# A change to a kernel

A Trainium2 kernel in Tile for eight cores. Each change is traced through the code before it is run; then its result is given, and at the end why.

## The reference

~~~python
import numpy as np
import jax
import jax.numpy as jnp
def _softmax(x, axis=-1):
    return jax.nn.softmax(x, axis=axis)
def _gelu(x):
    return jax.nn.gelu(x, approximate=True)
def _silu(x):
    return jax.nn.silu(x)
def _sigmoid(x):
    return jax.nn.sigmoid(x)
def _layernorm(x, axis=-1, eps=1e-05):
    m = jnp.mean(x, axis=axis, keepdims=True)
    v = jnp.var(x, axis=axis, keepdims=True)
    return (x - m) / jnp.sqrt(v + eps)
def _scatter_add(tgt, idx, src, axis=0):
    return tgt.at[idx].add(src)
def _segment_sum(src, seg, n):
    return jax.ops.segment_sum(src, seg, n)
kernel_name = 'mk_sandwich_d1_jaxref_r8_5503b9'
def setup_float32(seed: int=0):
    np.random.seed(seed)
    _w = jnp.asarray
    def _L0_attn_setup():
        import jax, jax.numpy as jnp
        import numpy as np
        from jax import lax
        BLOCK_LEN = 128
        NEG_INF = -1000000000.0
        key = jax.random.key(0)
        ks = jax.random.split(key, 8)
        N, L, Dm = (2, 1024, 512)
        W, H, dh = (128, 16, 64)
        s = lambda fan: 1.0 / np.sqrt(fan)
        return {'inputs': jax.random.normal(ks[0], (N, L, Dm), jnp.float32), 'conv_w': jax.random.normal(ks[1], (3, Dm, 3 * W), jnp.float32) * s(3 * Dm), 'conv_b': jnp.zeros((3 * W,), jnp.float32), 'wq': jax.random.normal(ks[2], (W, H, dh), jnp.float32) * s(W), 'bq': jnp.zeros((H, dh), jnp.float32), 'wk': jax.random.normal(ks[3], (W, H, dh), jnp.float32) * s(W), 'bk': jnp.zeros((H, dh), jnp.float32), 'wv': jax.random.normal(ks[4], (W, H, dh), jnp.float32) * s(W), 'bv': jnp.zeros((H, dh), jnp.float32), 'wo': jax.random.normal(ks[5], (H, dh, W), jnp.float32) * s(H * dh), 'bo': jnp.zeros((W,), jnp.float32), 'proj_w': jax.random.normal(ks[6], (W, Dm), jnp.float32) * s(W), 'proj_b': jnp.zeros((Dm,), jnp.float32)}
    _L0_attn_in = _L0_attn_setup()
    def _L0_ffn_setup():
        import jax, jax.numpy as jnp
        import numpy as np
        IMAGE_START_POS = 34
        Q_START = IMAGE_START_POS + 72 + 1
        Q_END = -1
        LORA_ALPHA = 32
        LORA_RANK = 16
        SCALING = LORA_ALPHA / LORA_RANK
        key = jax.random.key(0)
        ks = jax.random.split(key, 7)
        B_, S, D, O, E, R = (4, 256, 512, 512, 8, LORA_RANK)
        s = 0.02
        return {'x': jax.random.normal(ks[0], (B_, S, D), jnp.float32), 'W': jax.random.normal(ks[1], (O, D), jnp.float32) * s, 'b': jax.random.normal(ks[2], (O,), jnp.float32) * s, 'A': jax.random.normal(ks[3], (E, R, D), jnp.float32) * s, 'B': jax.random.normal(ks[4], (E, O, R), jnp.float32) * s, 'router_W': jax.random.normal(ks[5], (E, D), jnp.float32) * s, 'router_b': jax.random.normal(ks[6], (E,), jnp.float32) * s}
    _L0_ffn_in = _L0_ffn_setup()
    _d = {'L0_attn_inputs': _L0_attn_in['inputs'], 'L0_attn_conv_w': _L0_attn_in['conv_w'], 'L0_attn_conv_b': _L0_attn_in['conv_b'], 'L0_attn_wq': _L0_attn_in['wq'], 'L0_attn_bq': _L0_attn_in['bq'], 'L0_attn_wk': _L0_attn_in['wk'], 'L0_attn_bk': _L0_attn_in['bk'], 'L0_attn_wv': _L0_attn_in['wv'], 'L0_attn_bv': _L0_attn_in['bv'], 'L0_attn_wo': _L0_attn_in['wo'], 'L0_attn_bo': _L0_attn_in['bo'], 'L0_attn_proj_w': _L0_attn_in['proj_w'], 'L0_attn_proj_b': _L0_attn_in['proj_b'], 'L0_ffn_W': _L0_ffn_in['W'], 'L0_ffn_b': _L0_ffn_in['b'], 'L0_ffn_A': _L0_ffn_in['A'], 'L0_ffn_B': _L0_ffn_in['B'], 'L0_ffn_router_W': _L0_ffn_in['router_W'], 'L0_ffn_router_b': _L0_ffn_in['router_b']}
    _x0 = _d['L0_attn_inputs']
    _d['L0_attn_inputs'] = jax.random.normal(jax.random.fold_in(jax.random.key(0), 1), (1, 2048, 512), dtype=_x0.dtype)
    del _x0
    return _d
def reference_float32(L0_attn_inputs, L0_attn_conv_w, L0_attn_conv_b, L0_attn_wq, L0_attn_bq, L0_attn_wk, L0_attn_bk, L0_attn_wv, L0_attn_bv, L0_attn_wo, L0_attn_bo, L0_attn_proj_w, L0_attn_proj_b, L0_ffn_W, L0_ffn_b, L0_ffn_A, L0_ffn_B, L0_ffn_router_W, L0_ffn_router_b):
    def _L0_attn_ref(inputs, conv_w, conv_b, wq, bq, wk, bk, wv, bv, wo, bo, proj_w, proj_b):
        import jax, jax.numpy as jnp
        import numpy as np
        from jax import lax
        BLOCK_LEN = 128
        NEG_INF = -1000000000.0
        N, L, Dm = inputs.shape
        x = lax.conv_general_dilated(inputs, conv_w, window_strides=(1,), padding='SAME', dimension_numbers=('NWC', 'WIO', 'NWC')) + conv_b
        q, k, v = jnp.split(x, 3, axis=-1)
        W_ = q.shape[-1]
        nb = L // BLOCK_LEN
        q = q.reshape(N * nb, BLOCK_LEN, W_)
        k = k.reshape(N * nb, BLOCK_LEN, W_)
        v = v.reshape(N * nb, BLOCK_LEN, W_)
        dh = wq.shape[-1]
        qh = jnp.einsum('btd,dhe->bthe', q, wq) + bq
        kh = jnp.einsum('btd,dhe->bthe', k, wk) + bk
        vh = jnp.einsum('btd,dhe->bthe', v, wv) + bv
        scale = 1.0 / jnp.sqrt(jnp.asarray(dh, qh.dtype))
        scores = jnp.einsum('bqhe,bkhe->bhqk', qh * scale, kh)
        causal = jnp.tril(jnp.ones((BLOCK_LEN, BLOCK_LEN), bool))
        scores = jnp.where(causal, scores, NEG_INF)
        p = jax.nn.softmax(scores, axis=-1)
        o = jnp.einsum('bhqk,bkhe->bqhe', p, vh)
        o = jnp.einsum('bqhe,hed->bqd', o, wo) + bo
        o = o.reshape(N, L, W_)
        return o @ proj_w + proj_b
    def _L0_ffn_ref(x, W, b, A, B, router_W, router_b):
        import jax, jax.numpy as jnp
        import numpy as np
        IMAGE_START_POS = 34
        Q_START = IMAGE_START_POS + 72 + 1
        Q_END = -1
        LORA_ALPHA = 32
        LORA_RANK = 16
        SCALING = LORA_ALPHA / LORA_RANK
        x_q = x[:, Q_START:Q_END, :]
        q = x_q.mean(axis=1)
        logits = q @ router_W.T + router_b
        routing = jax.nn.softmax(logits, axis=-1)
        base = x @ W.T + b
        t = jnp.einsum('bsd,erd->bser', x, A)
        lora = jnp.einsum('bser,eor,be->bso', t, B, routing) * SCALING
        return base + lora
    x = L0_attn_inputs
    x = x + _layernorm(_L0_attn_ref(_layernorm(x, axis=-1), L0_attn_conv_w, L0_attn_conv_b, L0_attn_wq, L0_attn_bq, L0_attn_wk, L0_attn_bk, L0_attn_wv, L0_attn_bv, L0_attn_wo, L0_attn_bo, L0_attn_proj_w, L0_attn_proj_b), axis=-1)
    x = x + _layernorm(_L0_ffn_ref(_layernorm(x, axis=-1), L0_ffn_W, L0_ffn_b, L0_ffn_A, L0_ffn_B, L0_ffn_router_W, L0_ffn_router_b), axis=-1)
    return x
_drawn_inputs = setup_float32
def setup_float32(seed=0):
    import zlib
    import numpy as np
    out = dict(_drawn_inputs(seed))
    spreads = {'L0_attn_conv_b': (0.0, 0.1),
     'L0_attn_bq': (0.0, 0.1),
     'L0_attn_bk': (0.0, 2.0),
     'L0_attn_bv': (0.0, 0.1),
     'L0_attn_bo': (0.0, 0.1),
     'L0_attn_proj_b': (0.0, 0.1)}
    factors = {'L0_ffn_router_W': 8.0, 'L0_ffn_router_b': 64.0}
    for name, (base, spread) in spreads.items():
        noise = np.random.default_rng([zlib.crc32(name.encode()), seed]).standard_normal(out[name].shape)
        drawn = base * np.exp(spread * noise) if base else spread * noise
        out[name] = jnp.asarray(drawn.astype(out[name].dtype))
    for name, factor in factors.items():
        out[name] = (out[name] * factor).astype(out[name].dtype)
    return out
def setup_inputs():
    return {k: jnp.asarray(v).astype(jnp.bfloat16) for k, v in setup_float32(0).items()}
def reference(**inputs):
    out = reference_float32(**{k: v.astype(jnp.float32) for k, v in inputs.items()})
    return jax.tree.map(lambda v: v.astype(jnp.bfloat16), out)
~~~

## The kernel

This version passes the check below.

~~~python
import numpy as np
import concourse.bass as bass
import concourse.tile as tile
from concourse import mybir
from concourse.libnrt import PhysicalAddress, get_dma_mask_from_physical, logical_to_physical_core_id
BF = mybir.dt.bfloat16
F32 = mybir.dt.float32
ALU = mybir.AluOpType
ACT = mybir.ActivationFunctionType
AX = mybir.AxisListType
N_CORES = 8
L, DM, W, H, DH = 2048, 512, 128, 16, 64
TOK = L // N_CORES
NEG = -8.0e9
EPS = 1e-5
RT = DM ** -0.5
Q_START, Q_END = 107, L - 1
GROUPS = [list(range(N_CORES))]
def input_shard_spec():
    return {"L0_attn_inputs": (None, ("core_a", "core_b", "hbm"), None)}
def route(arm):
    rank = arm.logical % N_CORES
    first = arm.logical - rank
    me = arm.pa.phys
    to = []
    for r in range(N_CORES):
        ph = logical_to_physical_core_id(first + r, arm.node_id_4, trn_type="TRN2")
        pa = PhysicalAddress.from_phys(ph)
        to.append((pa.rid, pa.pnc, get_dma_mask_from_physical(me, ph), get_dma_mask_from_physical(ph, me)))
    return rank, to
def kernel(tc, ins, outs):
    nc = tc.nc
    out = outs[0]
    x_d = ins["L0_attn_inputs"]
    tab = np.zeros((N_CORES, 128, 18), np.float32)
    for r in range(N_CORES):
        for t in range(2):
            g = r * TOK + t * 128 + np.arange(128)
            tab[r, :, t] = ((g >= Q_START) & (g < Q_END)).astype(np.float32)
        if r > 0:
            tab[r, :, 2 + r - 1] = 1.0
        if r < N_CORES - 1:
            tab[r, :, 10 + r + 1] = 1.0
    tab_d = nc.inline_tensor(tab, name="masktab")
    ET = mybir.EngineType
    with (
        tc.sbuf_pool(name="sb", bufs=1) as sb,
        tc.sbuf_pool(name="wk", bufs=2) as wk,
        tc.sbuf_pool(name="pp", bufs=4) as ppool,
        tc.psum_pool(name="psc", bufs=4) as psc,
        tc.psum_pool(name="pso", bufs=2) as pso,
        tc.psum_pool(name="psm", bufs=2) as psm,
        tc.manual_schedule(engines={ET.PE, ET.DVE, ET.Activation, ET.Pool}),
    ):
        ident = sb.tile([128, 128], BF, name="ident")
        nc.gpsimd.memset(ident[:], 0.0)
        nc.gpsimd.affine_select(out=ident[:], in_=ident[:], compare_op=ALU.not_equal, fill=1.0,
                                base=0, pattern=[[-1, 128]], channel_multiplier=1)
        xt = sb.tile([128, 2, DM], BF, name="xt")
        nc.sync.dma_start(out=xt[:, 0, :], in_=x_d[0, 0:128, :])
        nc.scalar.dma_start(out=xt[:, 1, :], in_=x_d[0, 128:256, :])
        cw = sb.tile([128, 3, 4, 3 * W], BF, name="cw")
        cwv = ins["L0_attn_conv_w"].rearrange("k (c p) o -> p k c o", p=128)
        for k in (1, 0, 2):
            nc.sync.dma_start(out=cw[:, k], in_=cwv[:, k])
        pid = nc.sync.partition_id()
        mt = sb.tile([128, 18], F32, name="mt")
        nc.sync.dma_start(out=mt[:], in_=tab_d[bass.ds(pid, 1), :, :].rearrange("o p c -> (o p) c"))
        rows = sb.tile([20, 128], BF, name="rows")
        nc.gpsimd.dma_start(out=rows[0:3, :], in_=ins["L0_attn_conv_b"].rearrange("(r c) -> r c", c=128))
        nc.gpsimd.dma_start(out=rows[3:11, :], in_=ins["L0_attn_bq"].rearrange("(j h) e -> j (h e)", h=2))
        nc.gpsimd.dma_start(out=rows[11:19, :], in_=ins["L0_attn_bk"].rearrange("(j h) e -> j (h e)", h=2))
        nc.gpsimd.dma_start(out=rows[19:20, :], in_=ins["L0_attn_bo"].rearrange("(r c) -> r c", c=128))
        wq = sb.tile([128, H * DH], BF, name="wq")
        wk_ = sb.tile([128, H * DH], BF, name="wk_")
        wv = sb.tile([128, H * DH], BF, name="wv")
        nc.gpsimd.dma_start(out=wq[:], in_=ins["L0_attn_wq"].rearrange("w h e -> w (h e)"))
        pw = sb.tile([128, DM], BF, name="pw")
        brow = sb.tile([10, DM], BF, name="brow")
        wo = sb.tile([128, 8, W], BF, name="wo")
        bvT = sb.tile([128, 8], BF, name="bvT")
        wf = sb.tile([128, 4, DM], BF, name="wf")
        bfm = sb.tile([128, 8, 4, 16], BF, name="bfm")
        af = sb.tile([128, DM], BF, name="af")
        rb = sb.tile([128, 8], BF, name="rb")
        def late_loads():
            nc.scalar.dma_start(out=wk_[:], in_=ins["L0_attn_wk"].rearrange("w h e -> w (h e)"))
            nc.scalar.dma_start(out=wv[:], in_=ins["L0_attn_wv"].rearrange("w h e -> w (h e)"))
            nc.scalar.dma_start(out=wo[:].rearrange("p (g i) d -> p g (i d)", g=2),
                                in_=ins["L0_attn_wo"].rearrange("(g a) e d -> g (a e d)", g=2).rearrange("g (p f) -> p g f", p=128))
            nc.scalar.dma_start(out=wf[:], in_=ins["L0_ffn_W"].rearrange("(c p) d -> p c d", p=128))
        def later_loads():
            nc.gpsimd.dma_start(out=pw[:], in_=ins["L0_attn_proj_w"][:, :])
            nc.gpsimd.dma_start(out=brow[0:1, :], in_=ins["L0_attn_proj_b"].rearrange("(r c) -> r c", r=1))
            nc.gpsimd.dma_start(out=brow[1:2, :], in_=ins["L0_ffn_b"].rearrange("(r c) -> r c", r=1))
            nc.gpsimd.dma_start(out=brow[2:10, :], in_=ins["L0_ffn_router_W"][:, :])
            nc.gpsimd.dma_start(out=bfm[:].rearrange("p e c r -> p e (c r)"), in_=ins["L0_ffn_B"].rearrange("e (p c) r -> p e (c r)", c=4))
            nc.gpsimd.dma_start(out=bvT[:].rearrange("p (g i) -> p g i", g=2),
                                in_=ins["L0_attn_bv"].rearrange("(g a) e -> g (a e)", g=2).rearrange("g (p i) -> p g i", p=128))
            nc.gpsimd.dma_start(out=af[:], in_=ins["L0_ffn_A"].rearrange("e r d -> (e r) d"))
            nc.gpsimd.dma_start(out=rb[:], in_=ins["L0_ffn_router_b"].rearrange("(r c) -> r c", r=1).to_broadcast([128, 8]))
        warm = sb.tile([128, 512], BF, name="warm")
        nc.vector.memset(warm[:], 0.0)
        mhalf = sb.tile([128, 1], F32, name="mhalf")
        nc.vector.memset(mhalf[:], -0.5)
        mcol = sb.tile([128, 1], BF, name="mcol")
        nc.vector.memset(mcol[:], -1.0 / DM)
        junk = sb.tile([128, 6, DM], BF, name="junk")
        nc.scalar.activation(junk[0:1, 0, 0:1], mhalf[0:1, :], ACT.Exp)
        negmax = [sb.tile([128, 128], BF, name=f"negmax{u}") for u in range(4)]
        for u in range(4):
            nc.vector.memset(negmax[u][:], 0.0)
        def spin(n, pool=pso, tag="o", into=None):
            wps = pool.tile([128, 256], F32, name="wps", tag=tag)[:] if into is None else into
            for _ in range(n):
                nc.tensor.matmul(wps, warm[:, 0:128], warm[:, 0:256], start=True, stop=True)
        spin(18)
        def rstd(var, n, name, eng=None):
            r = sb.tile([n, 1], F32, name=name)
            ve = sb.tile([n, 1], F32, name=name + "v")
            (eng or nc.gpsimd).tensor_scalar_add(ve[:], var, EPS)
            nc.gpsimd.tensor_tensor(r[:], ve[:], mhalf[0:n, :], op=ALU.pow)
            return r
        xnT = sb.tile([128, 4, TOK + 2], BF, name="xnT")
        nmean, mvs, rs, vxs = [], [], [], []
        for t in range(2):
            st = wk.tile([128, 6], F32, name="st")
            nc.vector.bn_stats(st[:], xt[:, t, :])
            mv = sb.tile([128, 2], F32, name=f"mv{t}")
            nc.vector.bn_aggr(mv[:], st[:])
            mvs.append(mv)
            ve = sb.tile([128, 1], F32, name=f"ve{t}")
            vxs.append(ve)
            nc.vector.tensor_scalar_add(ve[:], mv[:, 1:2], EPS)
            r = sb.tile([128, 1], F32, name=f"r1{t}")
            nc.gpsimd.tensor_tensor(r[:], ve[:], mhalf[:], op=ALU.pow)
            rs.append(r)
        pwc = sb.tile([128, DM], BF, name="pwc")
        browc = sb.tile([10, DM], BF, name="browc")
        fold = sb.tile([128, 2, 384], F32, name="fold")
        pms = sb.tile([128, 1], F32, name="pms")
        bms = sb.tile([10, 1], F32, name="bms")
        cent = ((pw, pwc, pms, 128, 2), (brow, browc, bms, 10, 3))
        def proj_fold():
            for src, dst, m, n, k in cent:
                nc.gpsimd.tensor_tensor(fold[0:n, k - 2, 0:256], src[:, 0:256], src[:, 256:512], op=ALU.add)
                nc.gpsimd.tensor_tensor(fold[0:n, k - 2, 256:384], fold[0:n, k - 2, 0:128], fold[0:n, k - 2, 128:256], op=ALU.add)
        def proj_sum(w):
            src, dst, m, n, k = cent[w]
            nc.scalar.activation(junk[0:n, k, 0:128], fold[0:n, k - 2, 256:384], ACT.Identity, scale=-1.0 / DM, accum_out=m[:])
        def proj_centre(w):
            src, dst, m, n, k = cent[w]
            nc.vector.tensor_scalar_add(dst[:], src[:], m[:])
        for t in range(2):
            xn = wk.tile([128, DM], BF, name="xn")
            nc.vector.tensor_scalar(xn[:], xt[:, t, :], mvs[t][:, 0:1], rs[t][:], op0=ALU.subtract, op1=ALU.mult)
            tp = psm.tile([128, 4, 128], BF, name="tp", tag="misc")
            for c in range(4):
                nc.tensor.transpose(tp[:, c, :], xn[:, c * 128:(c + 1) * 128], ident[:])
            if t == 0:
                nc.scalar.copy(xnT[:, :, 1:129], tp[:])
            else:
                nc.vector.tensor_copy(xnT[:, :, 129:257], tp[:])
        cps = [psc.tile([128, TOK], F32, name=f"cps{o}", tag="sc") for o in range(3)]
        def conv(k, t, o, first=False, last=False):
            for c in range(4):
                nc.tensor.matmul(cps[o][:, t * 128:(t + 1) * 128], cw[:, k, c, o * W:(o + 1) * W],
                                 xnT[:, c, k + t * 128:k + t * 128 + 128], start=first and c == 0, stop=last and c == 3)
        for o in range(3):
            conv(1, 0, o, first=True)
        for k, t in ((1, 1), (0, 1), (2, 0)):
            for o in range(3):
                conv(k, t, o)
        bnd = sb.tile([128, 4, 2], BF, name="bnd")
        nc.scalar.copy(bnd[:, :, 0:1], xnT[:, :, 256:257])
        nc.scalar.copy(bnd[:, :, 1:2], xnT[:, :, 1:2])
        late_loads()
        bnds = sb.tile([128, 8, 4, 2], BF, name="bnds")
        with tc.collective(replica_groups=GROUPS, shared_outs=[bnds[:]], sems=1) as cb:
            cb.remote_dma_broadcast_einops(bnds[:].rearrange("p r c s -> p r (c s)"), bnd[:].rearrange("p c s -> p (c s)"),
                                           remote_sem=cb.sems[0], repeat="R p f -> S p R f")
            cb.wait_inc(cb.sems[0], 16, acquire=[bnds[:]])
            bsel = sb.tile([128, 4, 2, 8], BF, name="bsel")
            nc.vector.tensor_tensor(bsel[:], bnds[:].rearrange("p r c s -> p c s r"),
                                    mt[:, 2:18].rearrange("p (o s r) -> p o s r", o=1, s=2).to_broadcast([128, 4, 2, 8]), op=ALU.mult)
            with nc.allow_low_precision("one of eight terms is nonzero"):
                for i in range(2):
                    nc.vector.tensor_reduce(xnT[:, :, i * (TOK + 1):i * (TOK + 1) + 1], bsel[:, :, i:i + 1, :], axis=AX.X, op=ALU.add)
        cmask = sb.tile([128, 1, 128], BF, name="cmask")
        nc.gpsimd.memset(cmask[:], 0.0)
        nc.gpsimd.affine_select(out=cmask[:], in_=cmask[:], compare_op=ALU.is_ge, fill=NEG,
                                base=0, pattern=[[0, 1], [-1, 128]], channel_multiplier=1)
        cmaskT = sb.tile([128, 1, 128], BF, name="cmaskT")
        nc.gpsimd.memset(cmaskT[:], 0.0)
        nc.gpsimd.affine_select(out=cmaskT[:], in_=cmaskT[:], compare_op=ALU.is_ge, fill=NEG,
                                base=0, pattern=[[0, 1], [1, 128]], channel_multiplier=-1)
        later_loads()
        for t in range(2):
            nm = sb.tile([128, 1], F32, name=f"nmean{t}")
            nc.gpsimd.tensor_scalar_mul(nm[:], mvs[t][:, 0:1], -1.0)
            nmean.append(nm)
        cols = sb.tile([128, 20], F32, name="cols")
        tpb = psm.tile([128, 20], BF, name="tpb", tag="misc")
        nc.tensor.transpose(tpb[:], rows[:], ident[0:20, 0:20])
        nc.vector.tensor_copy(cols[:], tpb[:])
        qT, kT, vT = [sb.tile([128, TOK], BF, name=f"qkv{o}") for o in range(3)]
        for o in range(3):
            conv(0, 0, o)
            conv(2, 1, o, last=True)
        nc.vector.tensor_scalar_add(qT[:], cps[0][:], cols[:, 0:1])
        nc.scalar.activation(kT[:], cps[1][:], ACT.Identity, bias=cols[:, 1:2])
        nc.vector.tensor_scalar_add(vT[:], cps[2][:], cols[:, 2:3])
        qh = sb.tile([128, 8, TOK], BF, name="qh")
        kh = sb.tile([128, 8, TOK], BF, name="kh")
        vh = sb.tile([128, 2, H, DH + 1], BF, name="vh")
        nc.gpsimd.memset(vh[:, :, :, DH:DH + 1], 1.0)
        hps = {}
        def heads(i, pool, tag):
            for w, wt, xT in (("k", wk_, kT), ("q", wq, qT)):
                ps = hps[w, i] = pool.tile([128, 2, TOK], F32, name="h" + w, tag=tag)
                for d in range(2):
                    j = 2 * i + d
                    nc.tensor.matmul(ps[:, d, :], wt[:, j * 128:(j + 1) * 128], xT[:], start=True, stop=True)
        def q_evac(i):
            nc.vector.tensor_tensor(qh[:, 2 * i:2 * i + 2, :], hps["q", i][:],
                                    cols[:, 3 + 2 * i:5 + 2 * i].unsqueeze(2).to_broadcast([128, 2, TOK]), op=ALU.add)
        def k_evac(i, eng):
            if eng is nc.vector:
                nc.vector.tensor_tensor(kh[:, 2 * i:2 * i + 2, :], hps["k", i][:],
                                        cols[:, 11 + 2 * i:13 + 2 * i].unsqueeze(2).to_broadcast([128, 2, TOK]), op=ALU.add)
            else:
                for d in range(2):
                    j = 2 * i + d
                    nc.scalar.activation(kh[:, j, :], hps["k", i][:, d, :], ACT.Identity, bias=cols[:, 11 + j:12 + j])
        vps = {}
        def vheads(b, n, pool, tag, w):
            ps = vps[b, n] = pool.tile([128, w], F32, name="vps", tag=tag)
            nc.tensor.matmul(ps[:], vT[:, b * 128:(b + 1) * 128], wv[:, n * w:(n + 1) * w], start=True, stop=True)
        def v_evac(b, n, w):
            hn = w // DH
            nc.scalar.copy(vh[:, b, n * hn:n * hn + hn, 0:DH], vps[b, n][:].rearrange("p (h e) -> p h e", e=DH))
        oT = sb.tile([128, 8, TOK], BF, name="oT")
        onat = [sb.tile([128, 8, 2, 64], BF, name=f"onat{b}") for b in range(2)]
        nmTs = [sb.tile([128, 128], BF, name=f"nmT{u}") for u in range(4)]
        sc_t, nm_t, st_t, o_t, pts = {}, {}, {}, {}, {}
        def mask(u, par, pool=psc, tag="sc"):
            t = pool.tile([128, 4, 128], F32, name=f"s{par}", tag=tag)
            sc_t.setdefault(u, []).append(t)
            nc.tensor.matmul(t[:], ident[:], cmask[:, 0:1, :].to_broadcast([128, 4, 128]), start=True, stop=False)
        def scores(u):
            b, g = divmod(u, 2)
            bs = slice(b * 128, (b + 1) * 128)
            s2 = sc_t[u]
            for i in range(4):
                for par in range(2):
                    hs = slice(par * 64, par * 64 + 64)
                    j = g * 4 + i
                    nc.tensor.matmul(s2[par][:, i, :], qh[hs, j, bs], kh[hs, j, bs], start=False, stop=(i == 3))
        def rowmax(u, par):
            nc.vector.tensor_reduce(negmax[u][:, par * 64:par * 64 + 4], sc_t[u][par][:], axis=AX.X, op=ALU.max, negate=True)
        def maxT(u):
            tpm = nm_t[u] = psm.tile([128, 128], BF, name="tpm", tag="misc")
            nc.tensor.transpose(tpm[:], negmax[u][:], ident[:])
        def max_evac(u):
            nc.vector.tensor_copy(nmTs[u][:], nm_t[u][:])
        def T_alloc(u):
            st_t[u] = [psc.tile([128, 4, 128], F32, name=f"t{par}", tag="sc") for par in range(2)]
        masked = set()
        def maskT(u, par):
            masked.add(u)
            nc.tensor.matmul(st_t[u][par][:], ident[:], cmaskT[:].to_broadcast([128, 4, 128]), start=True, stop=False)
        def scoresT(u):
            b, g = divmod(u, 2)
            bs = slice(b * 128, (b + 1) * 128)
            s2 = st_t[u]
            for i in range(4):
                for par in range(2):
                    hs = slice(par * 64, par * 64 + 64)
                    j = g * 4 + i
                    nc.tensor.matmul(s2[par][:, i, :], kh[hs, j, bs], qh[hs, j, bs], start=u not in masked, stop=False)
                    nc.tensor.matmul(s2[par][:, i, :], ident[hs, par * 64 + i:par * 64 + i + 1].to_broadcast([64, 128]), nmTs[u][hs, :],
                                     start=False, stop=u not in masked or i == 3)
        def expsel(u):
            for par in range(2):
                p = ppool.tile([128, 4, 128], BF, name="p")
                nc.scalar.activation(p[:], st_t[u][par][:], ACT.Exp, scale=0.125)
                if u not in masked:
                    nc.gpsimd.affine_select(out=p[:], in_=p[:], compare_op=ALU.is_ge, fill=0.0,
                                            base=0, pattern=[[0, 4], [1, 128]], channel_multiplier=-1)
                pts[u, par] = p
        recs = {}
        def pv(u, pars=(0, 1), pool=pso, tag="o"):
            b, g = divmod(u, 2)
            for par in pars:
                p = pts[u, par]
                o = pool.tile([128, 4, 65], F32, name="o", tag=tag)
                for i in range(4):
                    h = 2 * (g * 4 + i) + par
                    nc.tensor.matmul(o[:, i, :], p[:, i, :], vh[:, b, h, :], start=True, stop=True)
                o_t[u, par] = o
        def rec(u, pars=(0, 1)):
            for par in pars:
                r = recs[u, par] = sb.tile([128, 4], F32, name=f"rec{u}{par}")
                nc.vector.reciprocal(r[:], o_t[u, par][:, :, 64])
        def norm(u, pars=(0, 1)):
            b, g = divmod(u, 2)
            for par in pars:
                nc.vector.tensor_tensor(onat[b][:, g * 4:g * 4 + 4, par, :], o_t[u, par][:, :, 0:64],
                                        recs[u, par][:].unsqueeze(2).to_broadcast([128, 4, 64]), op=ALU.mult)
        to_t = {}
        def outT(u, pool=psm, tag="misc"):
            b, g = divmod(u, 2)
            bs = slice(b * 128, (b + 1) * 128)
            tpo = pool.tile([128, 4, 128], BF, name="tpo", tag=tag)
            for i in range(4):
                nc.tensor.transpose(tpo[:, i, :], onat[b][:, g * 4:g * 4 + 4].rearrange("p j a (c i) -> p i (j a c)", i=4)[:, i, :], ident[:])
            to_t[u] = tpo
        def out_evac(u, eng):
            b, g = divmod(u, 2)
            (nc.scalar.copy if eng is nc.scalar else eng.tensor_copy)(oT[:, g * 4:g * 4 + 4, b * 128:(b + 1) * 128], to_t[u][:])
        fmn = sb.tile([128, 5], F32, name="fmn")
        wfT = sb.tile([128, 5, DM], BF, name="wfT")
        bfp = sb.tile([128, 4, 128], BF, name="bfp")
        def wsrc(dc, oc):
            return wf[:, oc, dc * 128:(dc + 1) * 128] if dc < 4 else bfp[:, oc, :]
        def ffn_means(dcs):
            if 0 in dcs:
                tw_t["mean"] = psm.tile([128, 5], F32, name="wmean", tag="misc")
            ps = tw_t["mean"]
            for dc in dcs:
                for oc in range(4):
                    nc.tensor.matmul(ps[:, dc:dc + 1], wsrc(dc, oc), mcol[:], start=(dc == 0 and oc == 0), stop=(dc == 4 and oc == 3))
        def means_evac():
            nc.scalar.copy(fmn[:], tw_t["mean"][:])
        bo2 = sb.tile([128, 1], F32, name="bo2")
        def bo_prep():
            bops = psm.tile([128, 1], F32, name="bops", tag="misc")
            for j in range(8):
                nc.tensor.matmul(bops[:], wo[:, j, :], bvT[:, j:j + 1], start=(j == 0), stop=(j == 7))
            tw_t["bo"] = bops
        def bo_evac():
            nc.vector.tensor_tensor(bo2[:], tw_t["bo"][:], cols[:, 19:20], op=ALU.add)
        tw_t = {}
        def ffn_T(dc):
            tp = tw_t[dc] = psm.tile([128, 4, 128], BF, name="tpw", tag="misc")
            for oc in range(4):
                nc.tensor.transpose(tp[:, oc, :], wsrc(dc, oc), ident[:])
        def ffn_evac(dc, eng):
            tp = tw_t[dc]
            dst = wfT[:, dc, :].rearrange("p (a b) -> p a b", a=4) if dc < 4 else wfT[:, dc, :].rearrange("p (b a) -> p a b", a=4)
            if eng is nc.scalar:
                nc.scalar.activation(dst, tp[:], ACT.Identity, bias=fmn[:, dc:dc + 1])
            else:
                nc.vector.tensor_scalar_add(dst, tp[:], fmn[:, dc:dc + 1])
        afT = sb.tile([128, 4, 128], BF, name="afT")
        rT = sb.tile([128, 4, 8], BF, name="rT")
        def a_T():
            tp = to_t["a"] = psc.tile([128, 4, 144], BF, name="tpa", tag="sc")
            for dc in range(4):
                nc.tensor.transpose(tp[:, dc, 128:138], browc[:, dc * 128:(dc + 1) * 128], ident[0:10, 0:10])
            for dc in range(4):
                nc.tensor.transpose(tp[:, dc, 0:128], af[:, dc * 128:(dc + 1) * 128], ident[:])
        def aT_evac():
            nc.scalar.copy(afT[:], to_t["a"][:, :, 0:128])
        def rT_evac():
            nc.scalar.copy(rT[:], to_t["a"][:, :, 130:138])
        x1 = sb.tile([128, 2, DM], F32, name="x1")
        xn2T = sb.tile([128, 4, TOK], BF, name="xn2T")
        xn2s = [sb.tile([128, DM], BF, name=f"xn2_{b}") for b in range(2)]
        aTs = [sb.tile([128, 128], BF, name=f"aT{b}") for b in range(2)]
        sst = [[sb.tile([128, 1], F32, name=f"ss{b}{i}") for i in range(3)] for b in range(2)]
        ys, r_y, r_2, ap_t = {}, {}, {}, {}
        def wo_mm(b, g):
            if g == 0:
                ap_t[b] = (psc if b == 0 else pso).tile([128, 128], F32, name="aps", tag="sc" if b == 0 else "o")
            for j in range(g * 4, g * 4 + 4):
                nc.tensor.matmul(ap_t[b][:], wo[:, j, :], oT[:, j, b * 128:(b + 1) * 128], start=(j == 0), stop=(j == 7))
        def a_evac(b, eng):
            if eng is nc.scalar:
                nc.scalar.activation(aTs[b][:], ap_t[b][:], ACT.Identity, bias=bo2[:])
            else:
                eng.tensor_scalar_add(aTs[b][:], ap_t[b][:], bo2[:])
        def proj_bias(b):
            ys[b] = [psc.tile([128, DM], F32, name="yps", tag="sc")]
            for y in ys[b]:
                nc.tensor.matmul(y[:], ident[0:2, 0:1].to_broadcast([2, 128]), browc[0:2, :], start=True, stop=False)
        def proj(b):
            for y in ys[b]:
                nc.tensor.matmul(y[:], aTs[b][:], pwc[:], start=False, stop=True)
        def y_sq(b):
            nc.scalar.activation(junk[:, b, :], ys[b][0][:], ACT.Square, scale=RT, accum_out=sst[b][0][:])
        def y_cov(b):
            nc.vector.scalar_tensor_tensor(junk[:, 2 + b, :], ys[b][-1][:], 2.0 / DM, xt[:, b, :], op0=ALU.mult, op1=ALU.mult,
                                           accum_out=sst[b][1][:])
        ybf = [sb.tile([128, DM], BF, name=f"ybf{b}") for b in range(2)]
        wts = [[sb.tile([128, 1], BF, name=f"wt{b}{i}") for i in range(2)] for b in range(2)]
        def y_copy(b):
            nc.scalar.copy(ybf[b][:], ys[b][0][:])
        mrs = [sb.tile([128, 1], F32, name=f"mr{b}") for b in range(2)]
        def tok_m(b):
            nc.vector.tensor_tensor(mrs[b][:], mt[:, b:b + 1], r_y[b][:], op=ALU.mult)
        def tok_w(b):
            nc.vector.tensor_tensor(wts[b][0][:], mt[:, b:b + 1], r_2[b][:], op=ALU.mult)
            nc.vector.tensor_tensor(wts[b][1][:], mrs[b][:], r_2[b][:], op=ALU.mult)
        mps_t = []
        def mps_mm(b, first, last):
            if first:
                mps_t.append(psm.tile([128, 12], F32, name="mps", tag="misc"))
            for src, w in ((xt[:, b, :], wts[b][0]), (ybf[b][:], wts[b][1])):
                for c in range(4):
                    nc.tensor.matmul(mps_t[0][:, c:c + 1], src[:, c * 128:(c + 1) * 128], w[:],
                                     start=first and c == 0 and w is wts[b][0], stop=last and c == 3 and w is wts[b][1])
        v1s = [sb.tile([128, 1], F32, name=f"v1{b}") for b in range(2)]
        v2s = [sb.tile([128, 1], F32, name=f"v2{b}") for b in range(2)]
        def y_r(b, eng):
            r_y[b] = rstd(sst[b][0][:], 128, f"ry{b}", eng)
        def y_var(b, eng):
            for src, dst, add in ((sst[b][0], v1s[b], sst[b][1]), (v1s[b], v2s[b], vxs[b])):
                if eng is nc.scalar:
                    nc.scalar.activation(dst[:], src[:], ACT.Identity, scale=r_y[b][:], bias=add[:])
                else:
                    eng.tensor_scalar(dst[:], src[:], r_y[b][:], add[:], op0=ALU.mult, op1=ALU.add)
        def y_r2(b):
            r_2[b] = sb.tile([128, 1], F32, name=f"r2{b}")
            nc.gpsimd.tensor_tensor(r_2[b][:], v2s[b][:], mhalf[:], op=ALU.pow)
        def y_norm(b):
            nc.vector.scalar_tensor_tensor(x1[:, b, :], ys[b][-1][:], r_y[b][:], xt[:, b, :], op0=ALU.mult, op1=ALU.add)
        def x1_norm(b, eng):
            if eng is nc.scalar:
                nr = sb.tile([128, 1], F32, name=f"nr{b}")
                nc.gpsimd.tensor_tensor(nr[:], nmean[b][:], r_2[b][:], op=ALU.mult)
                nc.scalar.activation(xn2s[b][:], x1[:, b, :], ACT.Identity, scale=r_2[b][:], bias=nr[:])
            else:
                eng.tensor_scalar(xn2s[b][:], x1[:, b, :], nmean[b][:], r_2[b][:], op0=ALU.add, op1=ALU.mult)
        def xn2_T(b):
            tp = to_t["x", b] = psm.tile([128, 4, 128], BF, name="tpx", tag="misc")
            for c in range(4):
                nc.tensor.transpose(tp[:, c, :], xn2s[b][:, c * 128:(c + 1) * 128], ident[:])
        def xn2_evac(b, eng):
            (nc.scalar.copy if eng is nc.scalar else eng.tensor_copy)(xn2T[:, :, b * 128:(b + 1) * 128], to_t["x", b][:])
        fps = {}
        def fps_alloc(b):
            fps[b] = [(pso, psc)[b].tile([128, 256], F32, name="fps", tag=("o", "sc")[b]) for h in range(2)]
        def base_bias(b):
            for h in range(2):
                nc.tensor.matmul(fps[b][h][:], ident[0:2, 1:2].to_broadcast([2, 128]), browc[0:2, h * 256:h * 256 + 256], start=True, stop=False)
        def base(b, cs):
            for c in cs:
                for h in range(2):
                    nc.tensor.matmul(fps[b][h][:], xn2T[:, c, b * 128:(b + 1) * 128], wfT[:, c, h * 256:h * 256 + 256], start=False, stop=False)
        rb8 = sb.tile([128, 8], F32, name="rb8")
        onehot = sb.tile([128, 8], F32, name="onehot")
        def late_consts():
            nc.gpsimd.tensor_copy(bfp[:].rearrange("p c (e r) -> p e c r", r=16), bfm[:])
            nc.gpsimd.tensor_scalar_mul(rb8[:], rb[:], 1.0 / N_CORES)
            nc.gpsimd.memset(onehot[:], 2.0)
            nc.gpsimd.affine_select(out=onehot[:], in_=onehot[:], compare_op=ALU.is_ge, fill=0.0,
                                    base=0, pattern=[[-16, 8]], channel_multiplier=1)
            nc.gpsimd.affine_select(out=onehot[:], in_=onehot[:], compare_op=ALU.is_ge, fill=0.0,
                                    base=15, pattern=[[16, 8]], channel_multiplier=-1)
        V, S, G = nc.vector, nc.scalar, nc.gpsimd
        proj_fold()
        late_consts()
        heads(0, psc, "sc")
        q_evac(0)
        k_evac(0, S)
        heads(1, psc, "sc")
        q_evac(1)
        k_evac(1, S)
        heads(2, pso, "o")
        q_evac(2)
        k_evac(2, S)
        mask(0, 0)
        mask(0, 1)
        scores(0)
        rowmax(0, 0)
        heads(3, psm, "misc")
        q_evac(3)
        k_evac(3, S)
        rowmax(0, 1)
        mask(1, 0)
        mask(1, 1)
        vheads(0, 0, psm, "misc", 512)
        proj_sum(0)
        v_evac(0, 0, 512)
        scores(1)
        mask(2, 0, pso, "o")
        proj_sum(1)
        proj_centre(0)
        maxT(0)
        max_evac(0)
        rowmax(1, 0)
        rowmax(1, 1)
        mask(2, 1, pso, "o")
        T_alloc(0)
        scoresT(0)
        expsel(0)
        scores(2)
        vheads(0, 1, psm, "misc", 512)
        v_evac(0, 1, 512)
        rowmax(2, 0)
        maxT(1)
        max_evac(1)
        rowmax(2, 1)
        T_alloc(1)
        mask(3, 0)
        mask(3, 1)
        scoresT(1)
        expsel(1)
        scores(3)
        maxT(2)
        proj_centre(1)
        rowmax(3, 0)
        max_evac(2)
        rowmax(3, 1)
        pv(0)
        vheads(1, 0, psm, "misc", 512)
        v_evac(1, 0, 512)
        T_alloc(2)
        T_alloc(3)
        maskT(3, 0)
        scoresT(2)
        expsel(2)
        maxT(3)
        rec(0)
        norm(0, (0,))
        max_evac(3)
        norm(0, (1,))
        maskT(3, 1)
        vheads(1, 1, psm, "misc", 512)
        v_evac(1, 1, 512)
        scoresT(3)
        expsel(3)
        pv(1)
        rec(1)
        bo_prep()
        bo_evac()
        norm(1)
        outT(0)
        pv(2, pool=psc, tag="sc")
        ffn_means(range(0, 5))
        out_evac(0, S)
        means_evac()
        rec(2)
        norm(2)
        outT(1, psc, "sc")
        pv(3)
        out_evac(1, S)
        proj_bias(0)
        rec(3)
        norm(3)
        wo_mm(0, 0)
        outT(2)
        out_evac(2, S)
        wo_mm(0, 1)
        a_evac(0, S)
        outT(3)
        out_evac(3, V)
        proj(0)
        y_sq(0)
        wo_mm(1, 0)
        wo_mm(1, 1)
        a_evac(1, V)
        proj_bias(1)
        proj(1)
        ffn_T(0)
        y_sq(1)
        y_r(0, G)
        y_cov(0)
        y_copy(0)
        ffn_T(1)
        ffn_evac(0, S)
        y_var(0, V)
        tok_m(0)
        y_r(1, V)
        y_cov(1)
        y_copy(1)
        ffn_evac(1, S)
        y_r2(0)
        fps_alloc(0)
        spin(9, into=fps[0][0][:])
        ffn_T(2)
        a_T()
        rT_evac()
        aT_evac()
        y_var(1, V)
        tok_m(1)
        y_r2(1)
        y_norm(0)
        tok_w(0)
        spin(5, into=fps[0][0][:])
        base_bias(0)
        x1_norm(0, S)
        tok_w(1)
        mps_mm(0, True, False)
        mps_mm(1, False, True)
        ffn_evac(2, V)
        fps_alloc(1)
        spin(3, into=fps[1][0][:])
        mq = sb.tile([128, 4], BF, name="mq")
        nc.vector.tensor_copy(mq[:], mps_t[0][:, 0:4])
        lps = mps_t[0][:, 4:12]
        for c in range(4):
            nc.tensor.matmul(lps, mq[:, c:c + 1].to_broadcast([128, 128]), rT[:, c, :], start=(c == 0), stop=(c == 3))
        mine = sb.tile([128, 8], F32, name="mine")
        nc.vector.scalar_tensor_tensor(mine[:], lps, 1.0 / (Q_END - Q_START), rb8[:], op0=ALU.mult, op1=ALU.add)
        every = sb.tile([128, 8, 8], F32, name="every")
        allo = [[sb.tile([128, 8, 256], BF, name=f"allo{b}{h}") for h in range(2)] for b in range(2)]
        fin = [[sb.tile([128, 256], BF, name=f"fin{b}{h}") for h in range(2)] for b in range(2)]
        ov = out[0].rearrange("(r t p) d -> t p r d", r=8, t=2)
        with tc.collective(replica_groups=GROUPS, shared_outs=[every[:]] + [allo[b][h][:] for b in range(2) for h in range(2)], sems=9) as cc:
            recv = cc.sems[0]
            cc.remote_dma_broadcast_einops(every[:], mine[:], remote_sem=recv, repeat="R p f -> S p R f")
            cc.wait_inc(recv, 16, acquire=[every[:]])
            spin(2, into=fps[1][0][:])
            ffn_T(3)
            ffn_evac(3, S)
            spin(2, into=fps[1][0][:])
            xn2_T(0)
            xn2_evac(0, S)
            y_norm(1)
            ffn_T(4)
            spin(4, into=fps[1][0][:])
            base_bias(1)
            base(0, range(2))
            base(0, range(2, 4))
            tps = psm.tile([128, TOK], F32, name="tps", tag="misc")
            traw = [sb.tile([128, 128], BF, name=f"traw{b}") for b in range(2)]
            def lora_t(b):
                bs = slice(b * 128, (b + 1) * 128)
                for c in range(4):
                    nc.tensor.matmul(tps[:, bs], afT[:, c, :], xn2T[:, c, bs], start=(c == 0), stop=(c == 3))
            lg = sb.tile([128, 8], F32, name="lg")
            nc.vector.tensor_reduce(lg[:], every[:].rearrange("p r e -> p e r"), axis=AX.X, op=ALU.add)
            nm = sb.tile([128, 1], F32, name="nm")
            nc.vector.tensor_reduce(nm[:], lg[:], axis=AX.X, op=ALU.max, negate=True)
            ex = sb.tile([128, 8], F32, name="ex")
            sm = sb.tile([128, 1], F32, name="sm")
            nc.scalar.activation(ex[:], lg[:], ACT.Exp, bias=nm[:], accum_out=sm[:])
            x1_norm(1, V)
            lora_t(0)
            ffn_evac(4, S)
            nc.scalar.copy(traw[0][:], tps[:, 0:128])
            xn2_T(1)
            ex2 = sb.tile([128, 8], F32, name="ex2")
            num = sb.tile([128, 1], F32, name="num")
            nc.vector.scalar_tensor_tensor(ex2[:], ex[:], 1.0, onehot[:], op0=ALU.mult, op1=ALU.mult, accum_out=num[:])
            rsm = sb.tile([128, 1], F32, name="rsm")
            nc.vector.reciprocal(rsm[:], sm[:])
            ts = [sb.tile([128, 128], BF, name=f"ts{b}") for b in range(2)]
            sqs = [[sb.tile([128, 1], F32, name=f"sq{b}{h}") for h in range(2)] for b in range(2)]
            def lora_scale(b):
                nc.vector.tensor_scalar(ts[b][:], traw[b][:], num[:], rsm[:], op0=ALU.mult, op1=ALU.mult)
            def lora(b):
                for h in range(2):
                    nc.tensor.matmul(fps[b][h][:], ts[b][:], wfT[:, 4, h * 256:h * 256 + 256], start=False, stop=True)
            def f_rstd(b):
                for h in range(2):
                    nc.scalar.activation(junk[:, 4 + b, h * 256:h * 256 + 256], fps[b][h][:], ACT.Square, scale=RT, accum_out=sqs[b][h][:])
                ve = sb.tile([128, 1], F32, name=f"vf{b}")
                nc.vector.tensor_scalar(ve[:], sqs[b][0][:], EPS, sqs[b][1][:], op0=ALU.add, op1=ALU.add)
                r = sb.tile([128, 1], F32, name=f"rf{b}")
                nc.gpsimd.tensor_tensor(r[:], ve[:], mhalf[:], op=ALU.pow)
                rfs.append(r)
            def finish(b):
                for h in range(2):
                    cs = slice(h * 256, h * 256 + 256)
                    nc.vector.scalar_tensor_tensor(fin[b][h][:], fps[b][h][:], rfs[b][:], x1[:, b, cs], op0=ALU.mult, op1=ALU.add)
            rfs = []
            lora_scale(0)
            xn2_evac(1, V)
            lora(0)
            base(1, range(4))
            f_rstd(0)
            lora_t(1)
            nc.scalar.copy(traw[1][:], tps[:, 128:256])
            lora_scale(1)
            lora(1)
            finish(0)
            f_rstd(1)
            finish(1)
            pieces = [(b, h) for b in range(2) for h in range(2)]
            for arm in tc.SwitchCoreId([ET.Pool, ET.SP, ET.Activation], n=256):
                rank, to = route(arm)
                if rank == 0:
                    near = [r for r in range(1, N_CORES) if to[r][3].bit_count() == 16]
                    far = [r for r in range(1, N_CORES) if r not in near]
                    for b, h in pieces:
                        nc.gpsimd.dma_start(out=ov[b, :, 0, h * 256:h * 256 + 256], in_=fin[b][h][:])
                    for q, (b, h) in enumerate(pieces):
                        cs = slice(h * 256, h * 256 + 256)
                        for eng, k, ranks in ((nc.sync, 1 + 2 * q, near), (nc.scalar, 2 + 2 * q, far)):
                            if not ranks:
                                continue
                            runs = []
                            for r in ranks:
                                if runs and runs[-1][1] == r:
                                    runs[-1][1] = r + 1
                                else:
                                    runs.append([r, r + 1])
                            cc.wait_inc(cc.sems[k], sum(to[r][3].bit_count() for r in ranks), acquire=[allo[b][h][:, i:j] for i, j in runs])
                            for i, j in runs:
                                eng.dma_start(out=ov[b, :, i:j, cs], in_=allo[b][h][:, i:j, :])
                else:
                    rid, pnc, mask_, _ = to[0]
                    for q, (b, h) in enumerate(pieces):
                        k = 1 + 2 * q if mask_.bit_count() == 16 else 2 + 2 * q
                        cc.remote_dma(allo[b][h][:, rank, :], fin[b][h][:], remote_sem=cc.sems[k], pid=pnc, routing_id=rid, dma_engine_mask=mask_)
~~~

## The check

Each version is built for the chip and then run in the instruction-level simulator with its race detector on. The run must end, and the outputs must be finite and agree with the reference within bounds. A version can fail by a data race, a semaphore race, a deadlock, NaN or inf, wrong values, a read of memory that it has not written, or a refusal by the build. The simulator fills memory that was never written with NaN and refuses most reads of bytes that still belong to an earlier tile. Tile gives a tile its slot at its first write; tiles of one tag take their slots in the order in which the code first writes them, while other ready work may be reordered; a deadlock over slots is found when the kernel is built. The race detector takes semaphore waits and drains, with what follows from them, as order. Queue order serves between TensorE's matmuls and transposes, except in the row-tile case below; on another engine it does not order a compute instruction's write after an earlier compute instruction's read, whatever the distance. It also counts as data races, when nothing orders them, two engines on one PSUM bank and 32-partition quadrant, reads included; two matmuls from different row tiles of one tiling mode into one bank and quadrant; and two Pool instructions in which different Q7 cores both read or both write the same 16 partitions, the cores being counted from each operand's start partition. A wait on an engine's compute instruction covers its earlier compute instructions. Most reads of SBUF or PSUM bytes last written under another tensor's name are refused, padding included.

## Change 1, to the kernel above

~~~diff
--- before.py
+++ after.py
@@ -136,7 +136,8 @@
             nc.gpsimd.tensor_tensor(r[:], ve[:], mhalf[:], op=ALU.pow)
             rs.append(r)
         pwc = sb.tile([128, DM], BF, name="pwc")
-        browc = sb.tile([10, DM], BF, name="browc")
+        browc = sb.tile([128, DM], BF, name="browc")
+        nc.vector.memset(browc[:], 0.0)
         fold = sb.tile([128, 2, 384], F32, name="fold")
         pms = sb.tile([128, 1], F32, name="pms")
         bms = sb.tile([10, 1], F32, name="bms")
@@ -150,7 +151,7 @@
             nc.scalar.activation(junk[0:n, k, 0:128], fold[0:n, k - 2, 256:384], ACT.Identity, scale=-1.0 / DM, accum_out=m[:])
         def proj_centre(w):
             src, dst, m, n, k = cent[w]
-            nc.vector.tensor_scalar_add(dst[:], src[:], m[:])
+            nc.vector.tensor_scalar_add(dst[0:n, :], src[:], m[:])
         for t in range(2):
             xn = wk.tile([128, DM], BF, name="xn")
             nc.vector.tensor_scalar(xn[:], xt[:, t, :], mvs[t][:, 0:1], rs[t][:], op0=ALU.subtract, op1=ALU.mult)
@@ -357,7 +358,7 @@
         def a_T():
             tp = to_t["a"] = psc.tile([128, 4, 144], BF, name="tpa", tag="sc")
             for dc in range(4):
-                nc.tensor.transpose(tp[:, dc, 128:138], browc[:, dc * 128:(dc + 1) * 128], ident[0:10, 0:10])
+                nc.tensor.transpose(tp[:, dc, 128:138], browc[0:10, dc * 128:(dc + 1) * 128], ident[0:10, 0:10])
             for dc in range(4):
                 nc.tensor.transpose(tp[:, dc, 0:128], af[:, dc * 128:(dc + 1) * 128], ident[:])
         def aT_evac():
@@ -383,7 +384,7 @@
         def proj_bias(b):
             ys[b] = [psc.tile([128, DM], F32, name="yps", tag="sc")]
             for y in ys[b]:
-                nc.tensor.matmul(y[:], ident[0:2, 0:1].to_broadcast([2, 128]), browc[0:2, :], start=True, stop=False)
+                nc.tensor.matmul(y[:], ident[:, 0:1].to_broadcast([128, 128]), browc[:], start=True, stop=False)
         def proj(b):
             for y in ys[b]:
                 nc.tensor.matmul(y[:], aTs[b][:], pwc[:], start=False, stop=True)
@@ -405,7 +406,7 @@
         mps_t = []
         def mps_mm(b, first, last):
             if first:
-                mps_t.append(psm.tile([128, 12], F32, name="mps", tag="misc"))
+                mps_t.append(psc.tile([128, 12], F32, name="mps", tag="sc"))
             for src, w in ((xt[:, b, :], wts[b][0]), (ybf[b][:], wts[b][1])):
                 for c in range(4):
                     nc.tensor.matmul(mps_t[0][:, c:c + 1], src[:, c * 128:(c + 1) * 128], w[:],
@@ -443,7 +444,7 @@
             fps[b] = [(pso, psc)[b].tile([128, 256], F32, name="fps", tag=("o", "sc")[b]) for h in range(2)]
         def base_bias(b):
             for h in range(2):
-                nc.tensor.matmul(fps[b][h][:], ident[0:2, 1:2].to_broadcast([2, 128]), browc[0:2, h * 256:h * 256 + 256], start=True, stop=False)
+                nc.tensor.matmul(fps[b][h][:], ident[:, 1:2].to_broadcast([128, 128]), browc[:, h * 256:h * 256 + 256], start=True, stop=False)
         def base(b, cs):
             for c in cs:
                 for h in range(2):
@@ -549,16 +550,16 @@
         proj_bias(0)
         rec(3)
         norm(3)
-        wo_mm(0, 0)
         outT(2)
         out_evac(2, S)
+        wo_mm(0, 0)
         wo_mm(0, 1)
         a_evac(0, S)
         outT(3)
         out_evac(3, V)
+        wo_mm(1, 0)
         proj(0)
         y_sq(0)
-        wo_mm(1, 0)
         wo_mm(1, 1)
         a_evac(1, V)
         proj_bias(1)
@@ -578,30 +579,32 @@
         ffn_evac(1, S)
         y_r2(0)
         fps_alloc(0)
-        spin(9, into=fps[0][0][:])
+        spin(11, into=fps[0][0][:])
         ffn_T(2)
         a_T()
         rT_evac()
-        aT_evac()
         y_var(1, V)
         tok_m(1)
         y_r2(1)
         y_norm(0)
         tok_w(0)
-        spin(5, into=fps[0][0][:])
+        spin(2, into=fps[0][0][:])
         base_bias(0)
         x1_norm(0, S)
+        aT_evac()
         tok_w(1)
         mps_mm(0, True, False)
         mps_mm(1, False, True)
         ffn_evac(2, V)
-        fps_alloc(1)
-        spin(3, into=fps[1][0][:])
+        xn2_T(0)
+        xn2_evac(0, S)
+        ffn_T(3)
         mq = sb.tile([128, 4], BF, name="mq")
         nc.vector.tensor_copy(mq[:], mps_t[0][:, 0:4])
         lps = mps_t[0][:, 4:12]
         for c in range(4):
             nc.tensor.matmul(lps, mq[:, c:c + 1].to_broadcast([128, 128]), rT[:, c, :], start=(c == 0), stop=(c == 3))
+        ffn_evac(3, V)
         mine = sb.tile([128, 8], F32, name="mine")
         nc.vector.scalar_tensor_tensor(mine[:], lps, 1.0 / (Q_END - Q_START), rb8[:], op0=ALU.mult, op1=ALU.add)
         every = sb.tile([128, 8, 8], F32, name="every")
@@ -612,15 +615,10 @@
             recv = cc.sems[0]
             cc.remote_dma_broadcast_einops(every[:], mine[:], remote_sem=recv, repeat="R p f -> S p R f")
             cc.wait_inc(recv, 16, acquire=[every[:]])
-            spin(2, into=fps[1][0][:])
-            ffn_T(3)
-            ffn_evac(3, S)
-            spin(2, into=fps[1][0][:])
-            xn2_T(0)
-            xn2_evac(0, S)
             y_norm(1)
             ffn_T(4)
-            spin(4, into=fps[1][0][:])
+            ffn_evac(4, S)
+            fps_alloc(1)
             base_bias(1)
             base(0, range(2))
             base(0, range(2, 4))
@@ -637,13 +635,12 @@
             ex = sb.tile([128, 8], F32, name="ex")
             sm = sb.tile([128, 1], F32, name="sm")
             nc.scalar.activation(ex[:], lg[:], ACT.Exp, bias=nm[:], accum_out=sm[:])
-            x1_norm(1, V)
             lora_t(0)
-            ffn_evac(4, S)
             nc.scalar.copy(traw[0][:], tps[:, 0:128])
             xn2_T(1)
             ex2 = sb.tile([128, 8], F32, name="ex2")
             num = sb.tile([128, 1], F32, name="num")
+            x1_norm(1, V)
             nc.vector.scalar_tensor_tensor(ex2[:], ex[:], 1.0, onehot[:], op0=ALU.mult, op1=ALU.mult, accum_out=num[:])
             rsm = sb.tile([128, 1], F32, name="rsm")
             nc.vector.reciprocal(rsm[:], sm[:])
~~~

### Trace

1. The diff, in order.
 - `browc` grows from [10, 512] to [128, 512] BF with a VectorE memset to 0. `proj_centre` writes `dst[0:n, :]`.
 - `a_T` reads `browc[0:10, ...]`. `proj_bias` and `base_bias` contract over 128 rows with `ident[:, 0:1]` and `ident[:, 1:2]`.
 - `mps` moves from `psm`/"misc" (2 slots) to `psc`/"sc" (4 slots).
 - `wo_mm(0, 0)` moves after `out_evac(2, S)`. `wo_mm(1, 0)` moves before `proj(0)`.
 - Spin counts into `fps[0][0]` change to 11 and 2. `aT_evac` moves after `x1_norm(0, S)`.
 - `xn2_T(0)`, `xn2_evac(0, S)`, `ffn_T(3)` and `ffn_evac(3, V)` move ahead of the collective. The spins into `fps[1][0]` go, and `fps_alloc(1)` moves after `ffn_T(4)`.
 - `ffn_evac(4, S)` moves up directly behind `ffn_T(4)`. `x1_norm(1, V)` moves from before `lora_t(0)` to after `xn2_T(1)`.

2. `browc`, widened. Are all 128 rows written before a matmul reads them? The memset covers `browc[:]`, and `proj_centre(1)` overwrites rows 0 to 9 and stands before `proj_bias(0)`. In `proj_bias` the stationary operand at (p, m) is ident[p, 0], which is 1 only at p = 0, so the product is row 0, the projection bias. In `base_bias` it is ident[p, 1], which selects row 1, the FFN bias. Rows 2 to 9 are finite router weights and rows 10 to 127 are zeros, so nothing else is added. For n = 128, `pwc[0:128, :]` is the whole tile. `a_T` still transposes [10, 128] against `ident[0:10, 0:10]`. The SBUF cost is at most 1 KiB per partition, the same free size as before. This closes with the memset line.

3. Tag "sc", four slots, in first-write order near the end: `o` twice from `pv(2, pool=psc)`, `tpo` from `outT(1, psc, "sc")`, `yps` 0, `aps` 0, `yps` 1, `tpa`, `mps`, `fps[1][0]`, `fps[1][1]`.
 - `aps` 0 takes a slot that `norm(2)` frees, and `yps` 1 takes the other. `tpa` takes the one freed by `out_evac(1, S)`.
 - `mps` needs one: `aps` 0 was last read by `a_evac(0, S)` and `yps` 0 by `y_norm(0)`, both earlier in the code.
 - The two `fps[1]` tiles can take the remaining one of those two and the slot of `tpa`, whose readers are `rT_evac` and `aT_evac`. `yps` 1 is also freed by `y_norm(1)`, which now stands before `base_bias(1)`. `mps` itself is freed by `mine`.
 
 Could a wait close on itself? Each reader stands before the writer that waits for it, so there is no cycle.

4. Tag "misc", two slots: `ffn_T(0)`, `ffn_T(1)`, `ffn_T(2)`, `xn2_T(0)`, `ffn_T(3)`, `ffn_T(4)`, `tps`, `xn2_T(1)`.
 - `ffn_T(2)` waits for `ffn_evac(0, S)`. `xn2_T(0)` waits for `ffn_evac(1, S)`. `ffn_T(3)` waits for `ffn_evac(2, V)`, which precedes the `mq` copy on VectorE.
 - `ffn_T(4)` waits for `xn2_evac(0, S)`. `tps` waits for `ffn_evac(3, V)`, which stands between the `mq` copy and `mine`. The `mq` copy waits on `mps_mm`, earlier on TensorE than `ffn_T(3)`.
 - `xn2_T(1)` waits for `ffn_evac(4, S)`, now directly behind `ffn_T(4)`.
 
 No cycle here either.

5. Moved `wo_mm` calls. With `divmod(u, 2)`, u = 2 is b = 1, g = 0, so `wo_mm(1, 0)` reads `oT[:, 0:4, 128:256]`, written by `out_evac(2, S)`, which is earlier. `wo_mm(0, 0)` and `wo_mm(0, 1)` read what u = 0 and u = 1 wrote. `aps` 1 comes from "o", after `norm(3)` has read the `pv(3)` tiles. `wo_mm(1, 1)` follows `out_evac(3, V)`. `aps` 1 has a bank to itself between its start at j = 0 and stop at j = 7, so `proj(0)` in between clears none of its bits; the Trainium skill's PSUM page limits such a clear to the written bank and quadrants.

6. `mps` contents. The first matmul with start clears the bits of the bank, and columns 1 to 3 then overwrite. `lps` starts at c = 0 on columns 4 to 11 after `mq` has been read, since each `lps` matmul uses `mq` as its stationary operand. Columns 0 to 3 are not read again. This closes.

7. Removed and altered spins. `fps[1]` is now first written by `base_bias(1)` with start=True, over all 256 columns of each half. `fps[0][0]` still gets its spins before `base_bias(0)`, also with start=True. No value depends on the counts.

8. `xn2_T(0)` moved forward: it reads `xn2s[0]`, written by `x1_norm(0, S)`, which stands earlier. `base(0, range(2, 4))` reads `wfT` 2 and 3, whose evacuations precede it. `lora_t(0)` reads `afT`, written by `aT_evac`, now later on ScalarE but still ahead in the code. `ffn_evac(4, S)` reads `fmn`, long written. All close.

9. `x1_norm(1, V)` moved back. Does any reader of its output now come first? Its output is `xn2s[1]`, through `eng.tensor_scalar(xn2s[b][:], x1[:, b, :], ...)`. The only reader is `xn2_T(1)`: `nc.tensor.transpose(tp[:, c, :], xn2s[b][:, c * 128:(c + 1) * 128], ident[:])`. The new order is `lora_t(0)`, `nc.scalar.copy(traw[0][:], ...)`, `xn2_T(1)`, the two `tile` calls for `ex2` and `num`, then `x1_norm(1, V)`. The four transposes therefore stand before the write.

10. Is there another writer of `xn2s[1]`? The name appears only in its allocation, in `x1_norm` and in `xn2_T`. No memset covers it, and `x1_norm(0, S)` writes `xn2s[0]`, a separate tile. Could the scheduler put the write first? The helpers run when called, so dependencies are recorded in code order: the transpose has no earlier write to wait for, and the later `tensor_scalar` becomes a write after a read, held behind the transpose. TensorE and VectorE are also in the `manual_schedule` set. No schedule supplies the data.

11. Consequence: all 512 columns of `xn2s[1]` are read before their first write, when the tile has not even been given its slot. If a read got through, it would see the NaN fill or another tile's leftover bytes, then pass by `xn2_evac(1, V)` into `xn2T` columns 128 to 255, `base(1, range(4))` and `lora_t(1)`. NaN in the output would only be downstream of that read.

12. Forecast: the slot orders, the 128-row bias matmuls and the moved `wo_mm` calls hold. The certain fault, on every core and schedule, is `xn2_T(1)` reading the never-written `xn2s[1]` ahead of `x1_norm(1, V)`. A read of unwritten memory is met first; a NaN report or a build refusal of the same read are the lesser alternatives.

Verdict before the run: it reads memory that it has not written, or goes out of bounds (chance of passing: 2 in 100).

### Result

The version produced NaN or inf.

~~~text
concourse.bass_interp.WorkerFailure: Worker process crashed during simulation: 1 (exit code 1), 2 (exit code 1), 3 (exit code 1), 4 (exit code 1), 5 (exit code 1), 6 (exit code 1), 7 (exit code 1), 8 (exit code 1)
Worker 1 raised bass_rust.NonfiniteError: tpx_921 has 65536 nan elements, 100%
(The other workers' errors are in this exception's `raised`, and on stderr.)
~~~

## Trying a fix

Step 9 found this fault. `tpx_921` is the tile named `tpx` that `xn2_T(1)` fills, and its 65536 elements are 128 x 4 x 128, all taken from the unwritten `xn2s[1]`. `x1_norm(1, V)` must stand before that call.

~~~diff
--- before.py
+++ after.py
@@ -638,8 +638,8 @@
             lora_t(0)
             nc.scalar.copy(traw[0][:], tps[:, 0:128])
+            x1_norm(1, V)
             xn2_T(1)
             ex2 = sb.tile([128, 8], F32, name="ex2")
             num = sb.tile([128, 1], F32, name="num")
-            x1_norm(1, V)
             nc.vector.scalar_tensor_tensor(ex2[:], ex[:], 1.0, onehot[:], op0=ALU.mult, op1=ALU.mult, accum_out=num[:])
             rsm = sb.tile([128, 1], F32, name="rsm")
~~~

`y_norm(1)` and `y_r2(1)` precede the moved call, so all of `xn2s[1]` is written before the transposes read it. VectorE still runs it between the `nm` reduction and the `ex2` product, so no engine order changes except that `xn2_T(1)` now waits for it; nothing before that write needs the transposes. The remaining risk is a fault that the NaN hid, in later values; steps 3 and 4 find no cycle. Chance of passing: 93 in 100.

The patched version passed the check.

The run confirms the cause: with `x1_norm(1, V)` directly before `xn2_T(1)`, the version passed; it was not run on a chip. The patch cures the fault, since the transposes now read data that has been written, and it adds only the order that they need. It gives up only the call's later place in the code, as VectorE's own order is unchanged. Moving `xn2_T(1)` behind the `x1_norm(1, V)` of the failing version would serve too.

## Why change 1 failed

The deciding rule is that dependencies are recorded in code order, because the helpers run when called; it comes from the language as the code uses it. Before the change, `x1_norm(1, V)` stood ahead of `lora_t(0)` and so ahead of the transposes.

On a chip there would be harm too (not run): the transposes would take whatever bytes stood in that tile, and that half of each core's output rows would be wrong.

The trace in hindsight. Steps 9 and 10 decided it, and they hold. All eight workers failed, which fits step 12's claim of every core. Step 12 has one false statement: "A read of unwritten memory is met first; a NaN report or a build refusal of the same read are the lesser alternatives". The build went through, the read was carried out, and the first report was NaN in the transpose's output. The fault was therefore rightly found and the form of the failure wrongly forecast, in the verdict line as well. The open question of step 11, whether a read would get through, is settled: it did, and NaN came of it. The slot orders, the 128-row bias matmuls and the other moves of steps 2 to 8 stand unchanged in the patched version, which passed.

To carry over. When a change moves a helper call that writes a tile, find the tile's first reader in the new code order and check that the write still precedes it. A read of never-written memory that gets through in this simulator, as here, can show up as NaN in the reader's output.
